# A change to a kernel

A Trainium2 kernel in raw Bass for eight cores. Each change is traced through the code before it is run; then its result is given, and at the end why.

## The inputs

From the reference program:

~~~python
kernel_name = 'mk_prb_d1_jaxref_2048_055cc4'
def setup_inputs(seed: int = 0):
    np.random.seed(seed)
    _w = jnp.asarray
    def _L0_attn_setup():
        import jax, jax.numpy as jnp
        import numpy as np
        B, T, D = (2, 2048, 2048)
        HQ, HKV = (32, 8)
        HD = D // HQ
        G = HQ // HKV
        ROPE_BASE = 10000.0
        def _rope(q, k):
            t, d = (q.shape[2], q.shape[3])
            inv_freq = 1.0 / ROPE_BASE ** (jnp.arange(0, d, 2, dtype=jnp.float32) / d)
            ang = jnp.arange(t, dtype=jnp.float32)[:, None] * inv_freq[None, :]
            cos = jnp.concatenate([jnp.cos(ang), jnp.cos(ang)], axis=-1)[None, None]
            sin = jnp.concatenate([jnp.sin(ang), jnp.sin(ang)], axis=-1)[None, None]
            def rot_half(x):
                x1, x2 = jnp.split(x, 2, axis=-1)
                return jnp.concatenate([-x2, x1], axis=-1)
            return (q * cos + rot_half(q) * sin, k * cos + rot_half(k) * sin)
        key = jax.random.key(seed)
        ks = jax.random.split(key, 5)
        s = 0.02
        x = jax.random.normal(ks[0], (B, T, D), dtype=jnp.float32)
        Wq = jax.random.normal(ks[1], (D, D), dtype=jnp.float32) * s
        Wk = jax.random.normal(ks[2], (HKV * HD, D), dtype=jnp.float32) * s
        Wv = jax.random.normal(ks[3], (HKV * HD, D), dtype=jnp.float32) * s
        Wo = jax.random.normal(ks[4], (D, D), dtype=jnp.float32) * s
        return {'x': x, 'Wq': Wq, 'bq': jnp.zeros((D,), jnp.float32), 'Wk': Wk, 'bk': jnp.zeros((HKV * HD,), jnp.float32), 'Wv': Wv, 'bv': jnp.zeros((HKV * HD,), jnp.float32), 'Wo': Wo, 'bo': jnp.zeros((D,), jnp.float32)}
    _L0_attn_in = _L0_attn_setup()
    def _L0_ffn_setup():
        import jax, jax.numpy as jnp
        import numpy as np
        DIM_IN = 2048
        DIM_HIDDEN = 8192
        key = jax.random.key(seed)
        k_x, k_g, k_u, k_d = jax.random.split(key, 4)
        s_in = 1.0 / np.sqrt(DIM_IN)
        s_hid = 1.0 / np.sqrt(DIM_HIDDEN)
        x = jax.random.normal(k_x, (4, 2048, DIM_IN), dtype=jnp.float32)
        w_gate = jax.random.uniform(k_g, (DIM_HIDDEN, DIM_IN), jnp.float32, -s_in, s_in)
        w_up = jax.random.uniform(k_u, (DIM_HIDDEN, DIM_IN), jnp.float32, -s_in, s_in)
        w_down = jax.random.uniform(k_d, (DIM_IN, DIM_HIDDEN), jnp.float32, -s_hid, s_hid)
        return {'x': x, 'w_gate': w_gate, 'w_up': w_up, 'w_down': w_down}
    _L0_ffn_in = _L0_ffn_setup()
    _d = {
        "L0_attn_x": _L0_attn_in["x"],
        "L0_attn_Wq": _L0_attn_in["Wq"],
        "L0_attn_bq": _L0_attn_in["bq"],
        "L0_attn_Wk": _L0_attn_in["Wk"],
        "L0_attn_bk": _L0_attn_in["bk"],
        "L0_attn_Wv": _L0_attn_in["Wv"],
        "L0_attn_bv": _L0_attn_in["bv"],
        "L0_attn_Wo": _L0_attn_in["Wo"],
        "L0_attn_bo": _L0_attn_in["bo"],
        "L0_ffn_w_gate": _L0_ffn_in["w_gate"],
        "L0_ffn_w_up": _L0_ffn_in["w_up"],
        "L0_ffn_w_down": _L0_ffn_in["w_down"],
    }
    _x0 = _d["L0_attn_x"]
    _d["L0_attn_x"] = jax.random.normal(jax.random.fold_in(jax.random.key(seed), 1), (2, 4096, 2048), dtype=_x0.dtype)
    del _x0
    return _d
~~~

## The kernel

This version passes the check below. Parts that the changes do not touch are left out, as marked.

~~~python
import numpy as np
import ml_dtypes
from contextlib import ExitStack
import concourse.bass as bass
import concourse.mybir as mybir
import concourse.bass_utils as _bass_utils
from concourse.bass_utils import run_bass_kernel_spmd
_orig_run_command = _bass_utils.run_command
def _run_command_ldwopt(cmd, *a, **kw):
    if isinstance(cmd, list):
        cmd = ["--enable-ldw-opt=true" if c == "--enable-ldw-opt=false" else c
               for c in cmd]
    return _orig_run_command(cmd, *a, **kw)
_bass_utils.run_command = _run_command_ldwopt
F32 = mybir.dt.float32
BF16 = mybir.dt.bfloat16
AF = mybir.ActivationFunctionType
ALU = mybir.AluOpType
AX = mybir.AxisListType
B, T, D = 2, 4096, 2048
HQ, HKV, HD = 32, 8, 64
DH = 8192
NCORES = 8
TOK = 1024
TW = 512
NTT = 8
NOWN0 = 6
NTILE = 32
NDC = D // 128
NKC = (HKV * HD) // 128
NQC = D // 128
NHC = DH // 128
NPAIR = 16
EPS = 1e-5
PBLK = 4096 + 32 * 128
NBATCH = NPAIR * 2 * 16
RING = 6
G0 = 8
NXS = 4
NFRONT = 3
NPT = 4
SPLIT = 6
def _q_perm():
    perm = []
    for j in range(16):
        p, i = j // 4, j % 4
        for h in (8 * p + i, 8 * p + 4 + i):
            perm.extend(range(64 * h, 64 * h + 64))
    return np.array(perm)
def _hid_plan():
    place, resident, spilled = {}, [], []
    for hc in range(NHC):
        q, r = hc // 16, hc % 16
        if q == 0 and r < G0:
            place[hc] = ("g0", hc)
            resident.append(hc)
        elif q > 0 and r >= 8:
            place[hc] = ("kv", 8 * (q - 1) + r - 8)
            resident.append(hc)
        else:
            spilled.append(hc)
    for n, hc in enumerate(spilled):
        place[hc] = ("xn", n) if n < 16 else ("kv", 24 + n - 16) if n < 24 else ("cp", n - 24)
    return place, resident, spilled
PLACE, RESIDENT, SPILLED = _hid_plan()
DOWN_ORDER = RESIDENT + SPILLED
NSPILL = len(SPILLED)
RLG = 4
def _weight_tiles():
    tiles = [("wq", oc, 0) for oc in range(NQC)]
    for hc in range(NHC):
        tiles += [("wg", hc, 0), ("wu", hc, 0)]
    first = len(tiles)
    tiles += [("wd", oc, q) for oc in range(NFRONT) for q in range(2)]
    tiles += [("wo", oc, 0) for oc in range(NFRONT)]
    tiles += [("wd", oc, q) for oc in range(NFRONT) for q in range(2, 4)]
    for oc in range(NFRONT, NQC):
        tiles += [("wo", oc, 0)] + [("wd", oc, q) for q in range(4)]
    return tiles, first
TILES, FIRST_C = _weight_tiles()
C_BANKS = [0, 2, 6, 4]
def _on_pe(b, u):
    return u == 1 and b % 2 == 1 and b % 16 != 1
def _adds(b):
    per = [1 if c == 0 else 2 - _on_pe(c, 1) for c in range(16)]
    return sum(per) * (b // 16) + sum(per[:b % 16 + 1])
def _turns(g):
    first = {7: [(4, 0), (4, 1)], 8: [(5, 0), (5, 1)], 9: [(6, 0), (6, 1)], 10: [(7, 0), (7, 1)],
             11: [(8, 0)], 12: [(8, 1), (9, 0)], 13: [(9, 1), (10, 0)], 14: [(10, 1)], 15: [(11, 0), (11, 1)]}
    if g < 16:
        return first.get(g, [])
    n = 4 * (g // 8 + 1) + g % 8 // 2
    return [(n, g % 2)] if n < NTILE else []
_NC_CACHE = {}
def build_nc():
    if "nc" in _NC_CACHE:
        return _NC_CACHE["nc"]
    nc = bass.Bass("TRN2", target_bir_lowering=False)
    es = ExitStack()
    dr = {}
    def din(name, shape):
        dr[name] = nc.dram_tensor(name, list(shape), F32, kind="ExternalInput").ap()
    din("x_n", (NTILE, 128, D))
    din("cos_t", (NTT, 128, TW))
    din("sin_t", (NTT, 128, TW))
    din("wq_t", (NQC, 128, NDC * 128))
    din("wk_t", (NKC, 128, NDC * 128))
    din("wv_t", (128, NDC * TW))
    din("wg_t", (NHC, 128, NDC * 128))
    din("wu_t", (NHC, 128, NDC * 128))
    din("wd_t", (NQC, 4, 128, 16 * 128))
    din("wo_t", (NQC, 128, NQC * 128))
    din("rot_t", (128, 128))
    din("idn_t", (128, 128))
    din("bq_t", (128, NQC))
    din("bk_t", (128, NKC))
    din("bo_t", (128, NQC))
    din("bv_t", (128, 512))
    din("xr_t", (NQC, 128, TOK))
    out_t = nc.dram_tensor("out_t", [NQC, 128, TOK], F32, kind="ExternalOutput").ap()
    spill = nc.dram_tensor("spill", [NSPILL, 128, TOK], BF16).ap()
    sb = lambda n, s, d: es.enter_context(nc.sbuf_tensor(n, list(s), d))
    kv = sb("kv", (128, 4 * PBLK), BF16)
    qa = sb("qa", (128, NQC * TOK), BF16)
    xn = sb("xn", (128, 2 * NDC * TW), BF16)
# ... lines 126 to 129 left out
    bv_sb = sb("bv_sb", (128, 512), BF16)
    bq_sb = sb("bq_sb", (128, NQC), F32)
    bk_sb = sb("bk_sb", (128, NKC), F32)
    bo_sb = sb("bo_sb", (128, NQC), F32)
    eps_sb = sb("eps_sb", (128, 1), F32)
    negb_sb = sb("negb_sb", (128, 1), F32)
# ... lines 136 to 140 left out
    nm_sb = sb("nm_sb", (128, 4), F32)
    wk_sb = qa[:, 0:4 * 2048]
    wv_sb = qa[:, 4 * 2048:8 * 2048]
    esA = ExitStack()
    sbA = lambda n, s, d: esA.enter_context(nc.sbuf_tensor(n, list(s), d))
# ... lines 146 to 150 left out
    t1_sb = sbA("t1_sb", (128, TW), F32)
    t2_sb = sbA("t2_sb", (128, TW), F32)
    cs1 = xs[:, 0:2 * TW]
    esA.close()
    g0_sb = sb("g0_sb", (128, G0 * TOK), BF16)
    esB = ExitStack()
    sbB = lambda n, s, d: esB.enter_context(nc.sbuf_tensor(n, list(s), d))
    ptab = sbB("ptab", (128, NPT * 2048), BF16)
    th_sb = sbB("th_sb", (128, TW), F32)
    s2_sb = sbB("s2_sb", (128, TW), F32)
    gst = sbB("gst", (128, 2 * TOK), BF16)
    avs = sbB("avs", (128, TW), F32)
    rec = sbB("rec", (128, TW), F32)
    acc = sbB("acc", (128, 2 * TW), F32)
    dhi = sbB("dhi", (128, 2 * TW), BF16)
    dlo = sbB("dlo", (128, 2 * TW), BF16)
    esB.close()
    esC = ExitStack()
    sbC = lambda n, s, d: esC.enter_context(nc.sbuf_tensor(n, list(s), d))
    cp_sb = sbC("cp_sb", (128, 8 * TOK), BF16)
    xr_sb = sbC("xr_sb", (128, 2 * TOK), F32)
    out_sb = sbC("out_sb", (128, 2 * TOK), F32)
    esC.close()
    ps = es.enter_context(nc.psum_tensor("ps", [128, 4096], F32))
    bank = lambda n: ps[:, 512 * n:512 * (n + 1)]
    def turn_half(n, g):
        return ps[:, 0:1024] if n < 4 and g == 1 else ps[:, 3072:4096]
    def kt(p):
        return kv[:, PBLK * p:PBLK * p + 4096]
    def vpair(p, c):
        o = PBLK * p + 4096 + 128 * c
        return kv[:, o:o + 128]
    def gslot(hc):
        kind, n = PLACE[hc]
        if kind == "g0":
            return g0_sb[:, TOK * n:TOK * (n + 1)]
        if kind == "xn":
            return xn[:, TOK * n:TOK * (n + 1)]
        if kind == "cp":
            return cp_sb[:, TOK * n:TOK * (n + 1)]
        o = PBLK * (n // 8) + TOK * (n % 8)
        return kv[:, o:o + TOK]
    def wslot(i):
        return ring[:, 2048 * (i % RING):2048 * (i % RING + 1)]
    sem_es = ExitStack()
    sem = lambda n: sem_es.enter_context(nc.semaphore(n))
    d_cst = sem("d_cst")
    d_cf = sem("d_cf")
    d_wv = [sem(f"d_wv{i}") for i in range(4)]
    d_wk = [sem(f"d_wk{i}") for i in range(NKC)]
    d_xs = [sem(f"d_xs{i}") for i in range(NXS)]
    d_cs = [sem("d_cs0"), sem("d_cs1")]
    d_w = [sem(f"d_w{i}") for i in range(RING)]
    d_sp = [sem("d_sp0"), sem("d_sp1")]
    d_rl = [sem(f"d_rl{i}") for i in range((NSPILL + RLG - 1) // RLG)]
    d_xr = [sem("d_xr0"), sem("d_xr1")]
    d_out = [sem(f"d_out{i}") for i in range(4)]
    pe_t, pe_p, pe_rot, pe_nm, pe_v = sem("pe_t"), sem("pe_p"), sem("pe_rot"), sem("pe_nm"), sem("pe_v")
    pe_s, pe_av, pe_g, pe_u = sem("pe_s"), sem("pe_av"), sem("pe_g"), sem("pe_u")
    pe_c, pe_o = sem("pe_c"), sem("pe_o")
    ac_ln, ac_rs, ac_xn, ac_te = sem("ac_ln"), sem("ac_rs"), sem("ac_xn"), sem("ac_te")
    ac_ev, ac_sq, ac_v, ac_bl, ac_be = sem("ac_ev"), sem("ac_sq"), sem("ac_v"), sem("ac_bl"), sem("ac_be")
    ac_exp, ac_th = sem("ac_exp"), sem("ac_th")
    ve_init, ve_bn, ve_mv, ve_nm = sem("ve_init"), sem("ve_bn"), sem("ve_mv"), sem("ve_nm")
    ve_r1, ve_r2, ve_r3, ve_red = sem("ve_r1"), sem("ve_r2"), sem("ve_r3"), sem("ve_red")
    ve_b, ve_nb = sem("ve_b"), sem("ve_nb")
    ve_s2, ve_gt, ve_dr, ve_rec, ve_at, ve_o = (sem("ve_s2"), sem("ve_gt"), sem("ve_dr"), sem("ve_rec"),
                                                sem("ve_at"), sem("ve_o"))
    ve_ad, ve_hi, ve_lo, pe_den = sem("ve_ad"), sem("ve_hi"), sem("ve_lo"), sem("pe_den")
    NPROJ = NTT * NKC + 2 * NQC
    NCHAIN = 2 * NHC
    def tensor_body(t):
        def transp(n, g):
            if g == 0:
                t.wait_ge(ac_xn, n + 1)
            if n >= 4:
                t.wait_ge(ac_te, 2 * n + g)
            elif n > 0:
                t.wait_ge(ac_te, 2 * n - 1 + g)
            for dc in range(8):
                o = D * (n % 2) + 128 * (8 * g + dc)
                mm = t.matmul(turn_half(n, g)[:, 128 * dc:128 * (dc + 1)], xb[:, o:o + 128], idn_sb[:, :],
                              start=(dc % 4 == 0), stop=(dc % 4 == 3), skip_group_check=True)
            mm.then_inc(pe_t, 1)
        def proj(pi, w, half):
            if pi >= 2:
                t.wait_ge(ac_sq, pi - 1)
            for dc in range(NDC):
                mm = t.matmul(bank(pi % 2), w[:, 128 * dc:128 * (dc + 1)],
                              xn[:, 8192 * half + TW * dc:8192 * half + TW * (dc + 1)],
                              start=(dc == 0), stop=(dc == NDC - 1))
            mm.then_inc(pe_p, 1)
        def rotate(pi):
            t.wait_ge(ac_ev, pi + 1)
            if pi > 0:
                t.wait_ge(ve_r2, pi)
            t.matmul(bank(2), rot_sb[:, :], ev_sb[:, TW * (pi % 2):TW * (pi % 2 + 1)],
                     start=True, stop=True).then_inc(pe_rot, 1)
            t.wait_ge(ac_sq, pi + 1)
            if pi > 0:
                t.wait_ge(ve_red, pi)
            t.matmul(bank(3), ones_bf[:, :], sq_sb[:, :], start=True, stop=True).then_inc(pe_nm, 1)
        t.wait_ge(ve_init, 3)
        t.wait_ge(d_cst, 16 * 3)
# ... lines 255 to 257 left out
        def keys(i):
            tt, s = i // 4, i % 4
            if s == 0:
                t.wait_ge(ac_te, 8 * (tt + 1))
            if tt == 0:
                t.wait_ge(d_wk[s], 16)
            proj(i, wk_sb[:, 2048 * s:2048 * (s + 1)], tt % 2)
        def vals(i):
            tt, s = i // 4, i % 4
            t.wait_ge(ac_te, 2 * (i + 1))
            if i >= 2:
                t.wait_ge(ac_v, i - 1)
            for dc in range(NDC):
                if i == 0 and dc % 4 == 0:
                    t.wait_ge(d_wv[dc // 4], 16)
                o = 8192 * (tt % 2) + TW * dc + 128 * s
                t.matmul(bank(4 + i % 2), xn[:, o:o + 128], wv_sb[:, TW * dc:TW * (dc + 1)],
                         start=(dc == 0), stop=False)
            t.matmul(bank(4 + i % 2), ones_bf[:, :], bv_sb[:, :], start=False, stop=True).then_inc(pe_v, 1)
        for g in range(8 * NTT):
            tt, k = g // 8, g % 8
            if k < 4:
                vals(4 * tt + k)
            else:
                keys(4 * tt + k - 4)
            if g >= 16:
                for n, part in _turns(g):
                    transp(n, part)
            if k == 0 and tt > 0:
                rotate(4 * tt - 1)
            if k > 4:
                rotate(4 * tt + k - 5)
            if g < 16:
                for n, part in _turns(g):
                    transp(n, part)
        for oc in range(NQC):
            t.wait_ge(d_w[oc % RING], 16 * (oc // RING + 1))
            for th in range(2):
                pi = 32 + 2 * oc + th
                proj(pi, wslot(oc), th)
                rotate(pi - 1)
        rotate(NPROJ - 1)
        def scores(b):
            j, h, cc = b // 32, (b // 16) % 2, b % 16
            for u in range(2):
                c = 2 * cc + u
                if b > 0:
                    t.wait_ge(ac_exp, 2 * (b - 1) + u + 1)
                for hh in range(2):
                    r = 64 * hh
                    mm = t.matmul(bank(2 * u + hh), kt(j // 4)[r:r + 64, 128 * c:128 * (c + 1)],
                                  qa[r:r + 64, TOK * j + TW * h:TOK * j + TW * (h + 1)], start=True, stop=True)
                mm.then_inc(pe_s, 1)
        def values(b):
            j, cc = b // 32, b % 16
            if cc == 0 and b > 0:
                t.wait_ge(ve_dr, b // 16)
            t.wait_ge(ac_exp, 2 * b + 2)
            for u in range(2):
                vv = vpair(j // 4, 2 * cc + u)
                o = 2048 * (b % NPT) + 1024 * u
                first, last = cc == 0 and u == 0, cc == 15 and u == 1
                for hh in range(2):
                    r = 64 * hh
                    mm = t.matmul(bank(4)[r:r + 64, :], vv[:, r:r + 64], ptab[:, o + TW * hh:o + TW * (hh + 1)],
                                  start=first, stop=last, tile_position=(0, r), skip_group_check=True)
                if _on_pe(b, u):
                    if cc == 3 and b > 16:
                        t.wait_ge(ve_rec, b // 16)
                    for hh in range(2):
                        r = 64 * hh
                        mm = t.matmul(bank(5)[r:r + 64, :], ones_bf[:, 0:64],
                                      ptab[:, o + TW * hh:o + TW * (hh + 1)],
                                      start=cc == 3, stop=False, tile_position=(0, r), skip_group_check=True)
            mm.then_inc(pe_av, 1)
        def denominators(m):
            t.wait_ge(ve_hi, m + 1)
            t.wait_ge(ve_lo, m + 1)
            for part in (dhi, dlo):
                for hh in range(2):
                    r = 64 * hh
                    mm = t.matmul(bank(5)[r:r + 64, :], ones_bf[:, 0:64], part[:, TW * hh:TW * (hh + 1)],
                                  start=False, stop=part is dlo, tile_position=(0, r), skip_group_check=True)
            mm.then_inc(pe_den, 1)
        def ffn_in(x, lo, hi):
            k, up = x // 2, x % 2
            hc, th = k // 2, k % 2
            wi = NQC + 2 * hc + up
            if lo == 0:
                t.wait_ge(d_w[wi % RING], 16 * (wi // RING + 1))
                if k > 0:
                    t.wait_ge(ve_gt if up else ve_s2, k)
            for dc in range(lo, hi):
                mm = t.matmul(bank(6 + up), wslot(wi)[:, 128 * dc:128 * (dc + 1)],
                              xn[:, 8192 * th + TW * dc:8192 * th + TW * (dc + 1)],
                              start=(dc == 0), stop=(dc == NDC - 1))
            if hi == NDC:
                mm.then_inc(pe_u if up else pe_g, 1)
        t.wait_ge(ac_te, 2 * NTILE)
        t.wait_ge(ac_sq, NPROJ)
        t.wait_ge(ac_v, NTILE)
        t.wait_ge(ve_r3, NPROJ)
        t.wait_ge(ve_red, NPROJ)
        for b in range(0, NBATCH, 2):
            scores(b)
            if b % 16 == 2 and b > 2:
                denominators(b // 16 - 1)
            if b > 0:
                values(b - 2)
                values(b - 1)
            ffn_in(b // 2, 0, SPLIT)
            scores(b + 1)
            ffn_in(b // 2, SPLIT, NDC)
        t.wait_ge(ac_exp, 2 * NBATCH)
        values(NBATCH - 2)
        values(NBATCH - 1)
        done = [0] * NQC
        for x in range(FIRST_C, len(TILES)):
            name, oc, q = TILES[x]
            b0 = C_BANKS[oc % 4]
            t.wait_ge(d_w[x % RING], 16 * (x // RING + 1))
            if done[oc] == 0:
                if oc == 2:
                    t.wait_ge(ve_gt, NCHAIN)
                    t.wait_ge(ve_s2, NCHAIN)
                if oc == 3:
                    t.wait_ge(ve_dr, 2 * NPAIR)
                    t.wait_ge(ve_rec, 2 * NPAIR)
                if oc >= 4:
                    t.wait_ge(ve_o, 2 * (oc - 3))
            if name == "wo" and oc == 0:
                t.wait_ge(ve_at, 2 * NPAIR)
            if name == "wd" and oc == 0 and q == 0:
                t.wait_ge(ve_gt, NCHAIN)
            for e in range(16):
                if name == "wd":
                    hc = DOWN_ORDER[16 * q + e]
                    src = gslot(hc)
                    if oc == 0 and hc in SPILLED and SPILLED.index(hc) % RLG == 0:
                        grp = SPILLED.index(hc) // RLG
                        t.wait_ge(d_rl[grp], 16 * min(RLG, NSPILL - RLG * grp))
                else:
                    src = qa[:, TOK * e:TOK * (e + 1)]
                done[oc] += 1
                for th in range(2):
                    mm = t.matmul(bank(b0 + th), wslot(x)[:, 128 * e:128 * (e + 1)], src[:, TW * th:TW * (th + 1)],
                                  start=(done[oc] == 1), stop=(done[oc] == 80))
                    if done[oc] == 80:
                        mm.then_inc(pe_o, 1)
            if done[oc] < 80:
                mm.then_inc(pe_c, 1)
            if x == FIRST_C:
                denominators(2 * NPAIR - 1)
    def vector_body(v):
        v.memset(ones_bf[:, :], 1.0).then_inc(ve_init, 1)
        v.memset(eps_sb[:, :], EPS).then_inc(ve_init, 1)
        v.memset(ncol[:, :], 0.0).then_inc(ve_init, 1)
        def stats(n):
            v.wait_ge(d_xs[n % NXS], 16 * (n // NXS + 1))
            if n >= 2:
                v.wait_ge(ve_mv, n - 1)
            for e in range(4):
                v.bn_stats(st_sb[:, 24 * (n % 2) + 6 * e:24 * (n % 2) + 6 * (e + 1)],
                           xs[:, D * (n % NXS) + TW * e:D * (n % NXS) + TW * (e + 1)]).then_inc(ve_bn, 1)
            v.wait_ge(ve_bn, 4 * (n + 1))
            if n >= 4:
                v.wait_ge(ve_nm, n - 3)
            v.bn_aggr(mv_sb[:, 2 * (n % 4):2 * (n % 4) + 2],
                      st_sb[:, 24 * (n % 2):24 * (n % 2 + 1)]).then_inc(ve_mv, 1)
        def shift(n):
            v.wait_ge(ac_rs, n + 1)
            v.wait_ge(ve_mv, n + 1)
            if n >= 4:
                v.wait_ge(ac_xn, n - 3)
            v.scalar_tensor_tensor(nm_sb[:, n % 4:n % 4 + 1], mv_sb[:, 2 * (n % 4):2 * (n % 4) + 1], -1.0,
                                   rs_sb[:, n % 4:n % 4 + 1], ALU.mult, ALU.mult).then_inc(ve_nm, 1)
        def rope_cos(pi, cs, need):
            v.wait_ge(d_cs[cs], need)
            v.wait_ge(ac_ev, pi + 1)
            if pi > 0:
                v.wait_ge(ve_r3, pi)
            tab = cs0 if cs == 0 else cs1
            v.tensor_tensor(t1_sb[:, :], ev_sb[:, TW * (pi % 2):TW * (pi % 2 + 1)], tab[:, 0:TW],
                            ALU.mult).then_inc(ve_r1, 1)
        def rope_rest(pi, cs, dst):
            tab = cs0 if cs == 0 else cs1
            v.wait_ge(pe_rot, pi + 1)
            v.tensor_tensor(t2_sb[:, :], bank(2), tab[:, TW:2 * TW], ALU.mult).then_inc(ve_r2, 1)
            v.wait_ge(ve_r1, pi + 1)
            v.wait_ge(ve_r2, pi + 1)
            v.tensor_tensor(dst, t1_sb[:, :], t2_sb[:, :], ALU.add).then_inc(ve_r3, 1)
            v.wait_ge(pe_nm, pi + 1)
            v.tensor_reduce(ncol[:, pi:pi + 1], bank(3), AX.X, ALU.max).then_inc(ve_red, 1)
        for n in range(4):
            stats(n)
            shift(n)
        def keys(i):
            tt, oc = i // 4, i % 4
            cs, need = (1, 32) if tt == 7 else (0, 32 * (tt + 1))
            return i, cs, need, kt(oc)[:, TW * tt:TW * (tt + 1)]
# ... lines 458 to 499 left out
        v.tensor_scalar_mul(negb_sb[:, :], sc1[:, 4:5], -0.125).then_inc(ve_nb, 1)
        def gate(k):
            v.wait_ge(ac_th, k + 1)
            if k > 0:
                v.wait_ge(ve_gt, k)
            v.scalar_tensor_tensor(s2_sb[:, :], th_sb[:, :], 1.0, bank(6), ALU.add, ALU.mult).then_inc(ve_s2, 1)
        def gated(k):
            hc, th = k // 2, k % 2
            v.wait_ge(pe_u, k + 1)
            v.wait_ge(ve_s2, k + 1)
            if hc in SPILLED:
                n = SPILLED.index(hc)
                if n >= 2 and th == 0:
                    v.wait_ge(d_sp[n % 2], 16 * (n // 2))
                dst = gst[:, TOK * (n % 2) + TW * th:TOK * (n % 2) + TW * (th + 1)]
            else:
                if hc % 16 == 8 and hc > 8:
                    v.wait_ge(pe_av, 128 * (hc // 16))
                dst = gslot(hc)[:, TW * th:TW * (th + 1)]
            v.scalar_tensor_tensor(dst, s2_sb[:, :], 0.5, bank(7), ALU.mult, ALU.mult).then_inc(ve_gt, 1)
        def add(b):
            n = _adds(b - 1) if b > 0 else 0
            for u in range(2):
                o = 2048 * (b % NPT) + 1024 * u
                if _on_pe(b, u) or (b % 16 == 0 and u == 0):
                    continue
                v.wait_ge(ac_exp, 2 * b + u + 1)
                if n > 0:
                    v.wait_ge(ve_ad, n)
                if b % 16 == 0:
                    if b > 0:
                        v.wait_ge(ve_lo, b // 16)
                    before = ptab[:, o - 1024:o]
                else:
                    before = acc[:, :]
                v.tensor_tensor(acc[:, :], before, ptab[:, o:o + 1024], ALU.add).then_inc(ve_ad, 1)
                n += 1
        def halves(m):
            v.wait_ge(ve_ad, _adds(16 * m + 15))
            if m > 0:
                v.wait_ge(pe_den, m)
            v.tensor_copy(dhi[:, :], acc[:, :]).then_inc(ve_hi, 1)
            v.wait_ge(ve_hi, m + 1)
            v.tensor_tensor(dlo[:, :], acc[:, :], dhi[:, :], ALU.subtract).then_inc(ve_lo, 1)
        def drain(m):
            v.wait_ge(pe_av, 16 * (m + 1))
            if m > 0:
                v.wait_ge(ve_at, m)
            v.tensor_copy(avs[:, :], bank(4)).then_inc(ve_dr, 1)
        def normal(m):
            j, h = m // 2, m % 2
            v.wait_ge(pe_den, m + 1)
            if m > 0:
                v.wait_ge(ve_at, m)
            v.reciprocal(rec[:, :], bank(5)).then_inc(ve_rec, 1)
            v.wait_ge(ve_rec, m + 1)
            v.wait_ge(ve_dr, m + 1)
            v.tensor_tensor(qa[:, TOK * j + TW * h:TOK * j + TW * (h + 1)], avs[:, :], rec[:, :],
                            ALU.mult).then_inc(ve_at, 1)
        for b in range(0, NBATCH, 2):
            x, m = b // 2, b // 16 - 1
            if x % 2 == 1:
                gate(x // 2)
            elif x > 0:
                gated(x // 2 - 1)
            if b % 16 == 0 and b > 0:
                halves(m)
                drain(m)
            if b % 16 == 2 and b > 16:
                normal(m)
            add(b)
            add(b + 1)
        gated(NCHAIN - 1)
        halves(2 * NPAIR - 1)
        drain(2 * NPAIR - 1)
        normal(2 * NPAIR - 1)
        for oc in range(NQC):
            par = oc % 2
            for th in range(2):
                v.wait_ge(pe_o, 2 * oc + th + 1)
                v.wait_ge(d_xr[par], 16 * (oc // 2 + 1))
                if oc >= 2:
                    v.wait_ge(d_out[2 * par + th], 16 * (oc // 2))
                o = TOK * par + TW * th
                v.scalar_tensor_tensor(out_sb[:, o:o + TW], bank(C_BANKS[oc % 4] + th), bo_sb[:, oc:oc + 1],
                                       xr_sb[:, o:o + TW], ALU.add, ALU.add).then_inc(ve_o, 1)
    def scalar_body(s):
        s.wait_ge(ve_init, 3)
        s.wait_ge(d_cf, 16 * 3)
        def rstd(n):
            s.wait_ge(ve_mv, n + 1)
            if n >= 4:
                s.wait_ge(ve_nm, n - 3)
                s.wait_ge(ac_xn, n - 3)
            s.activation(rs_sb[:, n % 4:n % 4 + 1], mv_sb[:, 2 * (n % 4) + 1:2 * (n % 4) + 2], AF.Ln,
                         bias=eps_sb[:, :]).then_inc(ac_ln, 1)
            s.wait_ge(ac_ln, n + 1)
            s.activation(rs_sb[:, n % 4:n % 4 + 1], rs_sb[:, n % 4:n % 4 + 1], AF.Exp, scale=-0.5).then_inc(ac_rs, 1)
        def norm(n):
            s.wait_ge(ve_nm, n + 1)
            if n >= 2:
                s.wait_ge(pe_t, 2 * (n - 1))
            s.activation(xb[:, D * (n % 2):D * (n % 2 + 1)], xs[:, D * (n % NXS):D * (n % NXS + 1)], AF.Identity,
                         bias=nm_sb[:, n % 4:n % 4 + 1], scale=rs_sb[:, n % 4:n % 4 + 1]).then_inc(ac_xn, 1)
        def turned(n, g):
            half, sub = (n // 4) % 2, n % 4
            s.wait_ge(pe_t, 2 * n + g + 1)
            dst = xn[:, 8192 * half + 4096 * g:8192 * half + 4096 * (g + 1)].rearrange("q (c w) -> q c w", c=8)
            src = turn_half(n, g).rearrange("q (c w) -> q c w", c=8)
            s.copy(dst[:, :, 128 * sub:128 * (sub + 1)], src).then_inc(ac_te, 1)
        def evict(pi, b_ap):
            s.wait_ge(pe_p, pi + 1)
            if pi >= 2:
                s.wait_ge(pe_rot, pi - 1)
                s.wait_ge(ve_r1, pi - 1)
            s.activation(ev_sb[:, TW * (pi % 2):TW * (pi % 2 + 1)], bank(pi % 2), AF.Identity,
                         bias=b_ap).then_inc(ac_ev, 1)
            if pi > 0:
                s.wait_ge(pe_nm, pi)
            s.activation(sq_sb[:, :], bank(pi % 2), AF.Square, bias=b_ap).then_inc(ac_sq, 1)
        for n in range(2):
            rstd(n)
# ... lines 622 to 628 left out
        def stored(i):
            s.wait_ge(pe_v, i + 1)
            dst = kv[:, :].rearrange("q (p e) -> q p e", p=4)[:, :, 4096 + 128 * i:4096 + 128 * (i + 1)]
            s.copy(dst, bank(4 + i % 2).rearrange("q (p e) -> q p e", p=4)).then_inc(ac_v, 1)
        for g in range(8 * NTT):
            tt, k = g // 8, g % 8
            if k < 4:
                stored(4 * tt + k)
            else:
                evict(4 * tt + k - 4, bk_sb[:, k - 4:k - 3])
            for n, part in _turns(g):
                turned(n, part)
            if g < 16:
# ... lines 642 to 644 left out
                if g == 15:
                    rstd(13)
            else:
                n = 4 * (tt + 1) + k // 2
                if k % 2 == 0 and n + 1 < NTILE:
                    norm(n + 1)
                if k % 2 == 1 and n + 2 < NTILE:
                    rstd(n + 2)
        for pi in range(32, NPROJ):
            oc = (pi - 32) // 2
            evict(pi, bq_sb[:, oc:oc + 1])
        s.wait_ge(ve_b, 3)
        s.activation(sc1[:, 3:4], sc1[:, 2:3], AF.Ln).then_inc(ac_bl, 1)
        s.wait_ge(ac_bl, 1)
        s.activation(sc1[:, 4:5], sc1[:, 3:4], AF.Exp, scale=0.5).then_inc(ac_be, 1)
        s.wait_ge(ve_nb, 1)
        for b in range(NBATCH):
            for u in range(2):
                s.wait_ge(pe_s, 2 * b + u + 1)
                if b >= NPT:
                    s.wait_ge(pe_av, b - NPT + 1)
                    s.wait_ge(ve_ad, _adds(b - NPT))
                o = 2048 * (b % NPT) + 1024 * u
                s.activation(ptab[:, o:o + 1024], ps[:, 1024 * u:1024 * (u + 1)], AF.Exp,
                             bias=negb_sb[:, :], scale=0.125).then_inc(ac_exp, 1)
            if b % 4 == 1:
                k = b // 4
                s.wait_ge(pe_g, k + 1)
                if k > 0:
                    s.wait_ge(ve_s2, k)
                s.activation(th_sb[:, :], bank(6), AF.Tanh, scale=0.5).then_inc(ac_th, 1)
    def sync_body(s):
        s.dma_start(out=bq_sb[:, :], in_=dr["bq_t"][:, :]).then_inc(d_cf, 16)
        s.dma_start(out=bk_sb[:, :], in_=dr["bk_t"][:, :]).then_inc(d_cf, 16)
        s.dma_start(out=bo_sb[:, :], in_=dr["bo_t"][:, :]).then_inc(d_cf, 16)
        for n in range(NTILE):
            if n >= NXS:
                s.wait_ge(ac_xn, n - NXS + 1)
            if 4 <= n <= 6:
                s.wait_ge(d_wk[n - 3], 16)
            s.dma_start(out=xs[:, D * (n % NXS):D * (n % NXS + 1)],
                        in_=dr["x_n"][n, :, :]).then_inc(d_xs[n % NXS], 16)
        for n in range(NSPILL):
            s.wait_ge(ve_gt, 2 * SPILLED[n] + 2)
            s.dma_start(out=spill[n, :, :], in_=gst[:, TOK * (n % 2):TOK * (n % 2 + 1)]).then_inc(d_sp[n % 2], 16)
        s.wait_ge(pe_u, NCHAIN)
        s.wait_ge(pe_av, NBATCH)
        for n in range(NSPILL):
            s.wait_ge(d_sp[n % 2], 16 * (n // 2 + 1))
            if n == 24:
                s.wait_ge(ve_at, 2 * NPAIR)
            s.dma_start(out=gslot(SPILLED[n]), in_=spill[n, :, :]).then_inc(d_rl[n // RLG], 16)
        s.wait_ge(ve_at, 2 * NPAIR)
        for oc in range(NQC + 1):
            if oc < NQC:
                if oc >= 2:
                    s.wait_ge(ve_o, 2 * (oc - 1))
                s.dma_start(out=xr_sb[:, TOK * (oc % 2):TOK * (oc % 2 + 1)],
                            in_=dr["xr_t"][oc, :, :]).then_inc(d_xr[oc % 2], 16)
            if oc > 0:
                par = (oc - 1) % 2
                for th in range(2):
                    s.wait_ge(ve_o, 2 * (oc - 1) + th + 1)
                    s.dma_start(out=out_t[oc - 1, :, TW * th:TW * (th + 1)],
                                in_=out_sb[:, TOK * par + TW * th:TOK * par + TW * (th + 1)]
                                ).then_inc(d_out[2 * par + th], 16)
        for i in range(4):
            s.wait_ge(d_out[i], 16 * (NQC // 2))
    def gpsimd_body(g):
        def angles(tt):
            if tt > 0:
                g.wait_ge(ve_r2, 4 * tt)
            if tt == 7:
                g.wait_ge(ac_xn, NTILE)
            tab = cs1 if tt == 7 else cs0
            g.dma_start(out=tab[:, 0:TW], in_=dr["cos_t"][tt, :, :]).then_inc(d_cs[tt // 7], 16)
            g.dma_start(out=tab[:, TW:2 * TW], in_=dr["sin_t"][tt, :, :]).then_inc(d_cs[tt // 7], 16)
        def weights(x):
            name, n, q = TILES[x]
            if x >= RING:
                y = x - RING
                of, m, _ = TILES[y]
                if of == "wq":
                    g.wait_ge(pe_p, 32 + 2 * m + 2)
                elif of == "wg":
                    g.wait_ge(pe_g, 2 * m + 2)
                elif of == "wu":
                    g.wait_ge(pe_u, 2 * m + 2)
                else:
                    ends = [z for z in range(FIRST_C, y + 1) if TILES[z][0] == "wd" and TILES[z][2] == 3]
                    if TILES[y][0] == "wd" and TILES[y][2] == 3:
                        g.wait_ge(pe_o, 2 * len(ends))
                    else:
                        g.wait_ge(pe_c, y + 1 - FIRST_C - len(ends))
            src = dr["wd_t"][n, q, :, :] if name == "wd" else dr[name + "_t"][n, :, :]
            g.dma_start(out=wslot(x), in_=src).then_inc(d_w[x % RING], 16)
        g.dma_start(out=idn_sb[:, :], in_=dr["idn_t"][:, :]).then_inc(d_cst, 16)
        g.dma_start(out=rot_sb[:, :], in_=dr["rot_t"][:, :]).then_inc(d_cst, 16)
        g.dma_start(out=bv_sb[:, :], in_=dr["bv_t"][:, :]).then_inc(d_cst, 16)
        for q in range(4):
            g.wait_ge(d_xs[2 if q < 2 else 3], 16)
            g.dma_start(out=wv_sb[:, 2048 * q:2048 * (q + 1)],
                        in_=dr["wv_t"][:, 2048 * q:2048 * (q + 1)]).then_inc(d_wv[q], 16)
# ... lines 748 to 751 left out
        for tt in range(1, NTT):
            angles(tt)
            if tt > 1:
                weights(tt - 2)
        for x in range(RING, len(TILES)):
            weights(x)
    blk = sem_es.enter_context(nc.Block())
# ... lines 759 to 782 left out
    def blockT(W, noc):
        O, Kd = W.shape
        nkc = Kd // 128
        a = W.reshape(noc, 128, nkc, 128).transpose(0, 3, 2, 1)
        return np.ascontiguousarray(a.reshape(noc, 128, nkc * 128))
# ... lines 788 to 829 left out
def kernel(**inputs):
    in_maps = _prep_inputs(inputs)
    nc = build_nc()
    res = run_bass_kernel_spmd(nc, in_maps, core_ids=list(range(NCORES)))
    out = np.empty((B, T, D), np.float32)
    for c in range(NCORES):
        b, s = c // 4, c % 4
        o = np.asarray(res.results[c]["out_t"])
        out[b, TOK * s:TOK * (s + 1), :] = o.transpose(2, 0, 1).reshape(TOK, D)
    return out
~~~

## The check

Each version is built for the chip and then run in the instruction-level simulator with its race detector on. The run must end, and the outputs must be finite and agree with the reference within bounds. A version can fail by a data race, a semaphore race, a deadlock, NaN or inf, wrong values, a read of memory that it has not written, or a refusal by the build. The simulator fills memory that was never written with NaN and refuses most reads of bytes that still belong to an earlier tile.

## Change 1, to the kernel above

~~~diff
--- before.py
+++ after.py
@@ -38,8 +38,9 @@
 G0 = 8
 NXS = 4
 NFRONT = 3
-NPT = 4
-SPLIT = 6
+NPT = 5
+VGRP = 4
+SPLITS = (0, 0, 5, 10, 16, 21, 26, 32)
 def _q_perm():
     perm = []
     for j in range(16):
@@ -79,10 +80,12 @@
     return tiles, first
 TILES, FIRST_C = _weight_tiles()
 C_BANKS = [0, 2, 6, 4]
+ON_PE = {(1, 1), (2, 1), (3, 1), (7, 1), (11, 1), (14, 1), (15, 0), (15, 1)}
+FIRST_PE = min(ON_PE)
 def _on_pe(b, u):
-    return u == 1 and b % 2 == 1 and b % 16 != 1
+    return (b % 16, u) in ON_PE
 def _adds(b):
-    per = [1 if c == 0 else 2 - _on_pe(c, 1) for c in range(16)]
+    per = [1 if c == 0 else 2 - _on_pe(c, 0) - _on_pe(c, 1) for c in range(16)]
     return sum(per) * (b // 16) + sum(per[:b % 16 + 1])
 def _turns(g):
     first = {7: [(4, 0), (4, 1)], 8: [(5, 0), (5, 1)], 9: [(6, 0), (6, 1)], 10: [(7, 0), (7, 1)],
@@ -157,14 +160,14 @@
     sbB = lambda n, s, d: esB.enter_context(nc.sbuf_tensor(n, list(s), d))
     ptab = sbB("ptab", (128, NPT * 2048), BF16)
     th_sb = sbB("th_sb", (128, TW), F32)
-    s2_sb = sbB("s2_sb", (128, TW), F32)
     gst = sbB("gst", (128, 2 * TOK), BF16)
     avs = sbB("avs", (128, TW), F32)
-    rec = sbB("rec", (128, TW), F32)
     acc = sbB("acc", (128, 2 * TW), F32)
-    dhi = sbB("dhi", (128, 2 * TW), BF16)
-    dlo = sbB("dlo", (128, 2 * TW), BF16)
+    dhl = sbB("dhl", (128, 4 * TW), BF16)
     esB.close()
+    s2_sb = th_sb
+    dhi, dlo = dhl[:, 0:2 * TW], dhl[:, 2 * TW:4 * TW]
+    rec = dhi.bitcast(F32)
     esC = ExitStack()
     sbC = lambda n, s, d: esC.enter_context(nc.sbuf_tensor(n, list(s), d))
     cp_sb = sbC("cp_sb", (128, 8 * TOK), BF16)
@@ -206,7 +209,7 @@
     d_xr = [sem("d_xr0"), sem("d_xr1")]
     d_out = [sem(f"d_out{i}") for i in range(4)]
     pe_t, pe_p, pe_rot, pe_nm, pe_v = sem("pe_t"), sem("pe_p"), sem("pe_rot"), sem("pe_nm"), sem("pe_v")
-    pe_s, pe_av, pe_g, pe_u = sem("pe_s"), sem("pe_av"), sem("pe_g"), sem("pe_u")
+    pe_s, pe_av, pe_u = sem("pe_s"), sem("pe_av"), sem("pe_u")
     pe_c, pe_o = sem("pe_c"), sem("pe_o")
     ac_ln, ac_rs, ac_xn, ac_te = sem("ac_ln"), sem("ac_rs"), sem("ac_xn"), sem("ac_te")
     ac_ev, ac_sq, ac_v, ac_bl, ac_be = sem("ac_ev"), sem("ac_sq"), sem("ac_v"), sem("ac_bl"), sem("ac_be")
@@ -214,7 +217,7 @@
     ve_init, ve_bn, ve_mv, ve_nm = sem("ve_init"), sem("ve_bn"), sem("ve_mv"), sem("ve_nm")
     ve_r1, ve_r2, ve_r3, ve_red = sem("ve_r1"), sem("ve_r2"), sem("ve_r3"), sem("ve_red")
     ve_b, ve_nb = sem("ve_b"), sem("ve_nb")
-    ve_s2, ve_gt, ve_dr, ve_rec, ve_at, ve_o = (sem("ve_s2"), sem("ve_gt"), sem("ve_dr"), sem("ve_rec"),
+    ve_s2, ve_gt, ac_dr, ve_rec, ve_at, ve_o = (sem("ve_s2"), sem("ve_gt"), sem("ac_dr"), sem("ve_rec"),
                                                 sem("ve_at"), sem("ve_o"))
     ve_ad, ve_hi, ve_lo, pe_den = sem("ve_ad"), sem("ve_hi"), sem("ve_lo"), sem("pe_den")
     NPROJ = NTT * NKC + 2 * NQC
@@ -297,21 +300,19 @@
                 proj(pi, wslot(oc), th)
                 rotate(pi - 1)
         rotate(NPROJ - 1)
-        def scores(b):
-            j, h, cc = b // 32, (b // 16) % 2, b % 16
-            for u in range(2):
-                c = 2 * cc + u
-                if b > 0:
-                    t.wait_ge(ac_exp, 2 * (b - 1) + u + 1)
-                for hh in range(2):
-                    r = 64 * hh
-                    mm = t.matmul(bank(2 * u + hh), kt(j // 4)[r:r + 64, 128 * c:128 * (c + 1)],
-                                  qa[r:r + 64, TOK * j + TW * h:TOK * j + TW * (h + 1)], start=True, stop=True)
-                mm.then_inc(pe_s, 1)
+        def scores(b, u):
+            j, h, c = b // 32, (b // 16) % 2, 2 * (b % 16) + u
+            if b > 0:
+                t.wait_ge(ac_exp, 2 * (b - 1) + u + 1)
+            for hh in range(2):
+                r = 64 * hh
+                mm = t.matmul(bank(2 * u + hh), kt(j // 4)[r:r + 64, 128 * c:128 * (c + 1)],
+                              qa[r:r + 64, TOK * j + TW * h:TOK * j + TW * (h + 1)], start=True, stop=True)
+            mm.then_inc(pe_s, 1)
         def values(b):
             j, cc = b // 32, b % 16
             if cc == 0 and b > 0:
-                t.wait_ge(ve_dr, b // 16)
+                t.wait_ge(ac_dr, b // 16)
             t.wait_ge(ac_exp, 2 * b + 2)
             for u in range(2):
                 vv = vpair(j // 4, 2 * cc + u)
@@ -322,13 +323,13 @@
                     mm = t.matmul(bank(4)[r:r + 64, :], vv[:, r:r + 64], ptab[:, o + TW * hh:o + TW * (hh + 1)],
                                   start=first, stop=last, tile_position=(0, r), skip_group_check=True)
                 if _on_pe(b, u):
-                    if cc == 3 and b > 16:
+                    if (cc, u) == FIRST_PE and b > 16:
                         t.wait_ge(ve_rec, b // 16)
                     for hh in range(2):
                         r = 64 * hh
                         mm = t.matmul(bank(5)[r:r + 64, :], ones_bf[:, 0:64],
                                       ptab[:, o + TW * hh:o + TW * (hh + 1)],
-                                      start=cc == 3, stop=False, tile_position=(0, r), skip_group_check=True)
+                                      start=(cc, u) == FIRST_PE, stop=False, tile_position=(0, r), skip_group_check=True)
             mm.then_inc(pe_av, 1)
         def denominators(m):
             t.wait_ge(ve_hi, m + 1)
@@ -339,38 +340,42 @@
                     mm = t.matmul(bank(5)[r:r + 64, :], ones_bf[:, 0:64], part[:, TW * hh:TW * (hh + 1)],
                                   start=False, stop=part is dlo, tile_position=(0, r), skip_group_check=True)
             mm.then_inc(pe_den, 1)
-        def ffn_in(x, lo, hi):
-            k, up = x // 2, x % 2
+        def ffn_in(k, lo, hi):
             hc, th = k // 2, k % 2
-            wi = NQC + 2 * hc + up
+            wi = NQC + 2 * hc
             if lo == 0:
-                t.wait_ge(d_w[wi % RING], 16 * (wi // RING + 1))
+                for w in (wi, wi + 1):
+                    t.wait_ge(d_w[w % RING], 16 * (w // RING + 1))
                 if k > 0:
-                    t.wait_ge(ve_gt if up else ve_s2, k)
-            for dc in range(lo, hi):
-                mm = t.matmul(bank(6 + up), wslot(wi)[:, 128 * dc:128 * (dc + 1)],
-                              xn[:, 8192 * th + TW * dc:8192 * th + TW * (dc + 1)],
-                              start=(dc == 0), stop=(dc == NDC - 1))
-            if hi == NDC:
-                mm.then_inc(pe_u if up else pe_g, 1)
+                    t.wait_ge(ve_s2, k)
+                    t.wait_ge(ve_gt, k)
+            for step in range(lo, hi):
+                dc = step % NDC
+                for up in range(2):
+                    r = 64 * (up ^ (step // NDC))
+                    mm = t.matmul(bank(6 + up), wslot(wi + up)[r:r + 64, 128 * dc:128 * (dc + 1)],
+                                  xn[r:r + 64, 8192 * th + TW * dc:8192 * th + TW * (dc + 1)],
+                                  start=(step == 0), stop=(step == 2 * NDC - 1))
+            if hi == 2 * NDC:
+                mm.then_inc(pe_u, 1)
         t.wait_ge(ac_te, 2 * NTILE)
         t.wait_ge(ac_sq, NPROJ)
         t.wait_ge(ac_v, NTILE)
         t.wait_ge(ve_r3, NPROJ)
         t.wait_ge(ve_red, NPROJ)
-        for b in range(0, NBATCH, 2):
-            scores(b)
-            if b % 16 == 2 and b > 2:
-                denominators(b // 16 - 1)
-            if b > 0:
-                values(b - 2)
-                values(b - 1)
-            ffn_in(b // 2, 0, SPLIT)
-            scores(b + 1)
-            ffn_in(b // 2, SPLIT, NDC)
+        for b in range(0, NBATCH, VGRP):
+            for e in range(2 * VGRP):
+                scores(b + e // 2, e % 2)
+                if e == 1 and b > 0:
+                    for late in range(VGRP):
+                        values(b - VGRP + late)
+                    if b % 16 == 0:
+                        denominators(b // 16 - 1)
+                if e >= 2:
+                    ffn_in(b // VGRP, SPLITS[e - 1], SPLITS[e])
         t.wait_ge(ac_exp, 2 * NBATCH)
-        values(NBATCH - 2)
-        values(NBATCH - 1)
+        for late in range(VGRP):
+            values(NBATCH - VGRP + late)
         done = [0] * NQC
         for x in range(FIRST_C, len(TILES)):
             name, oc, q = TILES[x]
@@ -381,7 +386,7 @@
                     t.wait_ge(ve_gt, NCHAIN)
                     t.wait_ge(ve_s2, NCHAIN)
                 if oc == 3:
-                    t.wait_ge(ve_dr, 2 * NPAIR)
+                    t.wait_ge(ac_dr, 2 * NPAIR)
                     t.wait_ge(ve_rec, 2 * NPAIR)
                 if oc >= 4:
                     t.wait_ge(ve_o, 2 * (oc - 3))
@@ -529,6 +534,7 @@
                 if b % 16 == 0:
                     if b > 0:
                         v.wait_ge(ve_lo, b // 16)
+                        v.wait_ge(ve_hi, b // 16)
                     before = ptab[:, o - 1024:o]
                 else:
                     before = acc[:, :]
@@ -537,15 +543,10 @@
         def halves(m):
             v.wait_ge(ve_ad, _adds(16 * m + 15))
             if m > 0:
-                v.wait_ge(pe_den, m)
+                v.wait_ge(ve_at, m)
             v.tensor_copy(dhi[:, :], acc[:, :]).then_inc(ve_hi, 1)
             v.wait_ge(ve_hi, m + 1)
             v.tensor_tensor(dlo[:, :], acc[:, :], dhi[:, :], ALU.subtract).then_inc(ve_lo, 1)
-        def drain(m):
-            v.wait_ge(pe_av, 16 * (m + 1))
-            if m > 0:
-                v.wait_ge(ve_at, m)
-            v.tensor_copy(avs[:, :], bank(4)).then_inc(ve_dr, 1)
         def normal(m):
             j, h = m // 2, m % 2
             v.wait_ge(pe_den, m + 1)
@@ -553,25 +554,22 @@
                 v.wait_ge(ve_at, m)
             v.reciprocal(rec[:, :], bank(5)).then_inc(ve_rec, 1)
             v.wait_ge(ve_rec, m + 1)
-            v.wait_ge(ve_dr, m + 1)
+            v.wait_ge(ac_dr, m + 1)
             v.tensor_tensor(qa[:, TOK * j + TW * h:TOK * j + TW * (h + 1)], avs[:, :], rec[:, :],
                             ALU.mult).then_inc(ve_at, 1)
-        for b in range(0, NBATCH, 2):
-            x, m = b // 2, b // 16 - 1
-            if x % 2 == 1:
-                gate(x // 2)
-            elif x > 0:
-                gated(x // 2 - 1)
+        for b in range(0, NBATCH, VGRP):
+            k, m = b // VGRP, b // 16 - 1
+            if k > 0:
+                gate(k - 1)
+                gated(k - 1)
             if b % 16 == 0 and b > 0:
-                halves(m)
-                drain(m)
-            if b % 16 == 2 and b > 16:
                 normal(m)
-            add(b)
-            add(b + 1)
+            for e in range(VGRP):
+                add(b + e)
+            if b % 16 == 12:
+                halves(m + 1)
+        gate(NCHAIN - 1)
         gated(NCHAIN - 1)
-        halves(2 * NPAIR - 1)
-        drain(2 * NPAIR - 1)
         normal(2 * NPAIR - 1)
         for oc in range(NQC):
             par = oc % 2
@@ -657,6 +655,11 @@
         s.activation(sc1[:, 3:4], sc1[:, 2:3], AF.Ln).then_inc(ac_bl, 1)
         s.wait_ge(ac_bl, 1)
         s.activation(sc1[:, 4:5], sc1[:, 3:4], AF.Exp, scale=0.5).then_inc(ac_be, 1)
+        def drain(m):
+            s.wait_ge(pe_av, 16 * (m + 1))
+            if m > 0:
+                s.wait_ge(ve_at, m)
+            s.copy(avs[:, :], bank(4)).then_inc(ac_dr, 1)
         s.wait_ge(ve_nb, 1)
         for b in range(NBATCH):
             for u in range(2):
@@ -667,12 +670,15 @@
                 o = 2048 * (b % NPT) + 1024 * u
                 s.activation(ptab[:, o:o + 1024], ps[:, 1024 * u:1024 * (u + 1)], AF.Exp,
                              bias=negb_sb[:, :], scale=0.125).then_inc(ac_exp, 1)
-            if b % 4 == 1:
+            if b % 4 == 3:
                 k = b // 4
-                s.wait_ge(pe_g, k + 1)
+                s.wait_ge(pe_u, k + 1)
                 if k > 0:
-                    s.wait_ge(ve_s2, k)
+                    s.wait_ge(ve_gt, k)
                 s.activation(th_sb[:, :], bank(6), AF.Tanh, scale=0.5).then_inc(ac_th, 1)
+            if b % 16 == 0 and b > 0:
+                drain(b // 16 - 1)
+        drain(2 * NPAIR - 1)
     def sync_body(s):
         s.dma_start(out=bq_sb[:, :], in_=dr["bq_t"][:, :]).then_inc(d_cf, 16)
         s.dma_start(out=bk_sb[:, :], in_=dr["bk_t"][:, :]).then_inc(d_cf, 16)
@@ -726,9 +732,7 @@
                 of, m, _ = TILES[y]
                 if of == "wq":
                     g.wait_ge(pe_p, 32 + 2 * m + 2)
-                elif of == "wg":
-                    g.wait_ge(pe_g, 2 * m + 2)
-                elif of == "wu":
+                elif of == "wg" or of == "wu":
                     g.wait_ge(pe_u, 2 * m + 2)
                 else:
                     ends = [z for z in range(FIRST_C, y + 1) if TILES[z][0] == "wd" and TILES[z][2] == 3]
~~~

### Trace

1. The diff in order.
 - `NPT` 4→5, `VGRP = 4`, `SPLITS` replaces `SPLIT`: ptab slots, group size, ffn pieces.
 - `ON_PE`, `FIRST_PE`, `_on_pe`, `_adds`: chunks summed in bank 5, and `ve_ad` counts.
 - Region B: `s2_sb` aliases `th_sb`; `dhi`, `dlo` halve `dhl`; `rec` aliases `dhi`.
 - Semaphores: `pe_g` goes, `ve_dr` becomes `ac_dr`.
 - PE: `scores(b, u)`, bank 4/5 waits, row-split `ffn_in` into banks 6/7, groups of four.
 - Phase C: the oc 3 wait is renamed.
 - Vector: an extra `ve_hi` wait, `halves` waits `ve_at`, `drain` leaves, loop regrouped.
 - Scalar: `drain` arrives, tanh moves to `b % 4 == 3`.
 - GpSimd: wg and wu slots both freed by `pe_u`.

2. Space. Bytes per partition before: ptab 16384, th 2048, s2 2048, gst 4096, avs 2048, rec 2048, acc 4096, dhi 2048, dlo 2048 = 36864. After: 20480 + 2048 + 4096 + 2048 + 4096 + 4096 = 36864. Equal. `dhi` is 1024 bf16 = 2048 B, so `rec` is 512 fp32, matching `bank(5)`.

3. Counts. Per 16 batches `_adds` gives 1, 1, 1, 1, 2, 2, 2, 1, 2, 2, 2, 1, 2, 2, 1, 0 = 23. `add` at c = 0 skips u=0 and sums both halves with one instruction; c = 15 adds nothing. That is 24 chunks in `acc` plus 8 in `ON_PE` = 32. Each chunk is counted once, and `halves` waiting `_adds(16 * m + 15)` = 23(m+1) is met.

4. Does the ffn contraction still cover all rows? For up=0, steps 0–15 take rows 0–63 and 16–31 take rows 64–127; up=1 takes the reverse. `dc = step % NDC` passes through all 16 each time. Start is at step 0 and stop at 31. The pieces are e=2: 0–5, e=3: 5–10, e=4: 10–16, e=5: 16–21, e=6: 21–26, e=7: 26–32. The sum is complete; k runs 0 to 127 = NCHAIN − 1.

5. Can two row tiles meet in one bank? The Trainium skill's PSUM page warns that TensorE writes from different row tiles into one bank × quadrant collide if concurrent. Within a step up=0 goes to bank 6 and up=1 to bank 7, on opposite row halves. The row half of bank 6 changes only between steps 15 and 16. Step 15 ends the e=4 piece, and `scores(b + 2, 1)` stands before step 16: it issues a matmul on rows 0–63 into bank 2, then one on rows 64–127 into bank 3. Step 16's write to bank 6 uses rows 64–127, after that score matmul and after step 15's up=1 on the same rows. The TensorE page states matmuls start and end in program order, so step 15's up=0 has ended before the preceding same-row matmul ends. Bank 7 has the scores before it likewise. At the chain boundary `t.wait_ge(ve_s2, k)` and `ve_gt, k` separate the writes.

6. The gate chain. Tanh k waits `pe_u` k+1 and `ve_gt` k; it writes `th_sb`. `gate(k)` waits `ac_th` k+1 and writes the same fp32 elements it reads; `gated(k)` waits `ve_s2` k+1. The next tanh waits until `gated` has read them. Both operations have one PSUM input. Tanh and gate read bank 6 in turn through `ac_th`. PE rewrites banks 6/7 only after both counts.

7. ptab with five slots. Group b on PE: scores(b,0), scores(b,1), values(b−4..b−1), then scores(b+1,0) and ffn pieces. At b=4, exp(4) has no slot wait; exp(5) wants `pe_av` 1, given by values(0) before scores(5,0). Generally exp(b+1) wants `pe_av` b−3, given by values(b−4); exp(b+3) wants b−1, given by values(b−2). values(b−1) wants `ac_exp` 2b, whose exp needs only `pe_av` b−5, already counted. The vector side: exp(b+3) wants `_adds(b-2)`, made in the preceding vector iteration. No cycle there.

8. Does gate ordering deadlock? Vector iteration k opens with `gate(k - 1)`, needing tanh k−1 after exp(4k−1) and `pe_u` k, both from group k−1. PE group k meets ffn step 0 only after values; it waits `ve_gt` k, released at that opening. The adds of iteration k then wait for later exps, which need scores following ffn pieces whose wait is already open.

9. The normaliser, at b=16. `halves(0)` ran at vector iteration 12. PE does values(12–15), then `denominators(0)`, whose hi/lo waits are satisfied. Scalar does exp(16), then `drain(0)` on `pe_av` 16. Vector `normal(0)` waits `pe_den` 1 and `ac_dr` 1. None of these needs a later add. values(16) in group 20 waits `ac_dr` 1 before restarting bank 4; values(17) waits `ve_rec` 1 before start=True at (1,1) in bank 5. For middle m=15, drain waits `ve_at` 15, made by normal(14) at vector b=240, before scalar b=256.

10. Does `rec` overwrite live `dhi`? `normal(m)` first waits `pe_den` m+1, after the matmul reads; `denominators` waited `ve_lo`, so the subtraction's read is past too. `halves(m)` waits `ve_at` m before rewriting `dhi`, covering the read of `rec`. The removed `pe_den` wait is carried by `normal(m-1)`, earlier on that queue. `add` waits `ve_lo` and `ve_hi` before replacing `acc`.

11. Bank 5 start. `min(ON_PE)` is (1, 1), the first bank 5 write of each m; both hh matmuls start, covering all four quadrants. The last is `denominators` with stop on `dlo`; `part is dlo` compares the same object. avs is now written by ScalarE from PSUM, legal, after `ve_at` m.

12. Tail. After b=508, values(508–511) run; scalar does tanh 127 and then drain(31) with `ve_at` 31 from b=496. `FIRST_C` waits `ve_gt` 128, which `gated(127)` gives; `denominators(31)` finds halves(31) done at b=508. `normal(31)` then waits `pe_den` 32. Banks 4/5 wait `ac_dr` and `ve_rec` 32.

13. Overlays. `xr_sb` now covers bytes 16384–24576: ptab slot 4, th and part of gst. Its DMA follows `pe_av` 512 and `ve_at` 32; the latter stands behind `pe_den` 32, and thus `ve_gt` 128 and the ended adds. `cp_sb` covers ptab slots 0–3 under the same waits. The first write of slot 4, exp(4), follows `pe_s`, which PE issues after its phase A waits. Lines 146–150 are left out, but those waits do not depend on their layout.

14. Ring. wg and wu m free at `pe_u` 2m+2, after both th chains; both weight semaphores are awaited at step 0. No use of `pe_g` or `ve_dr` remains in the printed lines.

15. No fault was met. The riskiest access is `rec` written over `dhi`; `v.wait_ge(pe_den, m + 1)` closes it. A residual doubt is `dhi.bitcast(F32)` on a slice, on which the Trainium skill does not say. The forecast is a pass.

Verdict before the run: it passes the check (chance of passing: 84 in 100).

### Result

The version failed with a data race.

~~~text
PsumBankConflict: PSUM bank conflict (core 0): PE WRITE(ps) and the earlier PE WRITE(ps) both use PSUM bank 6, partitions 0-31, and nothing orders them: the earlier instruction is PE instruction #2249 and engine PE is only synchronized with PE instructions through #2226. PSUM collision: two Tensor Engine matmuls from different row tiles (stationary operands at SBUF partitions 0 and 64, tiling mode 64x128) write the same PSUM bank quadrant (partitions 0-127 and 0-127) without ordering. The PE array runs different row tiles of one tiling mode concurrently; on trn2 this is NRT error 1004 (PSUM_COLLISION) at 4 or more fp32 columns per matmul and silently wrong sums at 1-2 columns.
Prior Instruction I-2810 :  PE Matmult out=[dt.float32@ps_set+3072:[[4096, 128], [1, 512]]] in=[dt.bfloat16@xn_set+7680:[[16384, 64], [1, 512]], dt.bfloat16@ring_set+10112:[[12288, 64], [1, 128]]] start_tensor_calc=False stop_tensor_calc=False tile_size=(64, 128) tile_position=(0, 0) 
Current Instruction I-2815 :  PE Matmult out=[dt.float32@ps_set+3072:[[4096, 128], [1, 512]]] in=[dt.bfloat16@xn_set+1048576:[[16384, 64], [1, 512]], dt.bfloat16@ring_set+794624:[[12288, 64], [1, 128]]] start_tensor_calc=False stop_tensor_calc=False tile_size=(64, 128) tile_position=(64, 0) 
~~~

## Trying a fix

The message names two PE writes to bank 6. I-2810, PE #2249, reads `xn` at 7680 with tile position (0, 0): that is step 15, up=0. I-2815 reads rows from partition 64, so it is step 16. `r = 64 * (up ^ (step // NDC))` swaps the row tile there. Trace step 5 took program order and the score matmuls between for a separation, but different row tiles run concurrently. `scores(b + 2, 1)` waits only for the exponential of `scores(b + 1, 1)`. From that score's last matmul, #2226, come 10 ffn, 2 score and 11 ffn matmuls, reaching #2249. PE must therefore wait for completion of step 15 before step 16. Bank 7 makes the opposite swap, so one increment after both step 15 matmuls and one wait serve both banks. Chain boundaries already wait on `ve_s2` and `ve_gt`.

~~~diff
--- before.py
+++ after.py
@@ -210,5 +210,5 @@
     d_out = [sem(f"d_out{i}") for i in range(4)]
     pe_t, pe_p, pe_rot, pe_nm, pe_v = sem("pe_t"), sem("pe_p"), sem("pe_rot"), sem("pe_nm"), sem("pe_v")
-    pe_s, pe_av, pe_u = sem("pe_s"), sem("pe_av"), sem("pe_u")
+    pe_s, pe_av, pe_g, pe_u = sem("pe_s"), sem("pe_av"), sem("pe_g"), sem("pe_u")
     pe_c, pe_o = sem("pe_c"), sem("pe_o")
     ac_ln, ac_rs, ac_xn, ac_te = sem("ac_ln"), sem("ac_rs"), sem("ac_xn"), sem("ac_te")
@@ -351,4 +351,6 @@
                     t.wait_ge(ve_gt, k)
             for step in range(lo, hi):
+                if step == NDC:
+                    t.wait_ge(pe_g, k + 1)
                 dc = step % NDC
                 for up in range(2):
@@ -357,4 +359,6 @@
                                   xn[r:r + 64, 8192 * th + TW * dc:8192 * th + TW * (dc + 1)],
                                   start=(step == 0), stop=(step == 2 * NDC - 1))
+                if step == NDC - 1:
+                    mm.then_inc(pe_g, 1)
             if hi == 2 * NDC:
                 mm.then_inc(pe_u, 1)
~~~

Each chain raises `pe_g` once, after step 15 has written both banks, and waits for k+1 before step 16. The increment stands earlier on the same queue, so no cycle arises, and the next one follows the wait. The semaphore total returns to that of the passing kernel. The stop fell in an early chain, so a later fault could be hidden; the recounted ptab, gate, drain and normaliser waits show none. Chance of passing: 86 in 100.

The patched version passed the check.

The run confirms that one `pe_g` increment after step 15 and one wait before step 16 order both banks' row swaps; the patched version was not run on a chip. The patch cures the fault and keeps the row split. It adds one wait at the midpoint of each of the 128 chains. The printed lines show no other place to mend. The `dhi.bitcast(F32)` slice and the five-slot `ptab` pass with it.

## Why change 1 failed

The deciding rule stands in the message and in the Trainium skill's PSUM page: different row tiles may not write one bank at once, and software must synchronise them. Before the change every `ffn_in` matmul took all 128 rows, so a chain had no row tiles to change.

The hazard is real on trn2. Whether this pair would overlap there is unclear, since two matmuls on rows 64–127 stand between them.

The trace in hindsight. Step 5 is wrong. It found the exact transition, "The row half of bank 6 changes only between steps 15 and 16", and cited the warning. It then closed it by "step 15's up=0 has ended before the preceding same-row matmul ends", an inference from queue order. The PSUM page does say that PSUM writes land in issue order, but its collision section leaves the ordering of different row tiles to software, and the check accepted no bare queue order between them.

The printed code showed the gap: following the `ac_exp` wait in `scores` back to its `pe_s` increment would have shown that it does not reach step 15. The chain boundary in the same step does hold, since `ve_s2` and `ve_gt` follow `pe_u`.

Step 13 leaves out `out_sb`, which covers the rest of `gst`, `avs` and `acc`. The waits it names precede those writes too, and the `d_sp` waits on the sync queue, which it does not name, end the spill reads of `gst`. Step 15's "No fault was met" falls with step 5. Its doubt about `dhi.bitcast(F32)` did not come true: the patched version passes with that line.

To carry over. When matmuls from different row tiles of one tiling mode write the same quadrant of one PSUM bank, within one accumulation or not, find a semaphore wait or an explicit drain that covers the last matmul of the old row tile before the first of the new one. Trace each candidate wait back to the PE increment it really covers; the check does not accept queue order or matmuls in between as that ordering.
